# A change to a kernel

A Trainium2 kernel in raw Bass. Each change is traced through the code before it is run; then its result is given, and at the end why.

## The inputs

From the reference program:

~~~python
kernel_name = 'mk_gps_d1_gnn_r8_44b1e4'
~~~

The reference program's inputs, by name, type and shape:

~~~text
x: float32 [1250, 512]
src: int32 [40000]
dst: int32 [40000]
edge_attr_20: float32 [40000, 20]
edge_attr_3: float32 [40000, 3]
edge_weight: float32 [40000]
L0_gnn_W_in2f_s: float32 [128, 128]
L0_gnn_W_in2f_v: float32 [128, 128]
L0_gnn_Wf1: float32 [20, 128]
L0_gnn_bf1: float32 [128]
L0_gnn_Wf2: float32 [128, 768]
L0_gnn_bf2: float32 [768]
L0_gnn_W1_s: float32 [256, 128]
L0_gnn_W1_v: float32 [256, 128]
L0_gnn_W2_s: float32 [128, 128]
L0_gnn_W2_v: float32 [128, 128]
L0_mix_Wq: float32 [512, 512]
L0_mix_Wk: float32 [512, 512]
L0_mix_Wv: float32 [512, 512]
L0_mix_Wo: float32 [512, 512]
L0_mix_bo: float32 [512]
L0_ffn_Ins_tk: float32 [1, 16, 512]
L0_ffn_gate_w: float32 [512, 8]
L0_ffn_expert_w: float32 [8, 512, 512]
L0_ffn_expert_b: float32 [8, 512]
L0_ffn_gamma_w: float32 [8, 512]
L0_ffn_beta_w: float32 [8, 512, 512]
L0_ffn_rmod_w: float32 [512, 8]
~~~

## The kernel

This version passes the check below. Parts that the changes do not touch are left out, as marked.

~~~python
from contextlib import ExitStack
import numpy as np
import concourse.bass as bass
from concourse import mybir
F32 = mybir.dt.float32
F32R = mybir.dt.float32r
BF16 = mybir.dt.bfloat16
I32 = mybir.dt.int32
ALU = mybir.AluOpType
ACT = mybir.ActivationFunctionType
AX_X = mybir.AxisListType.X
ds = bass.ds
# ... lines 13 to 55 left out
def gps_layer(nc, x, src, dst, edge_attr_20, edge_attr_3, edge_weight, W_in2f_s, W_in2f_v, Wf1, bf1, Wf2, bf2,
# ... lines 57 to 62 left out
    NB = 10
# ... lines 64 to 97 left out
    with ctx:
# ... lines 99 to 104 left out
        PS = ctx.enter_context(nc.psum_tensor("PS", [P, 8, 512], F32))
# ... lines 106 to 472 left out
        sv_psum, s_abs, s_ln, s_ready = sem("mixed_psum"), sem("s_abs"), sem("s_log"), sem("s_ready")
# ... lines 474 to 878 left out
        def _(act):
# ... lines 880 to 1013 left out
                if 0 <= t < NB and r == 2:
                    exp_q(t)
                if 0 <= t < NB and r == 4:
                    exp_k(t)
                if exists(i, c + 3):
                    log_part(i, c + 3)
                if exists(i, c + 4):
                    radial(i, c + 4)
                if 0 <= t < NB and r == 4:
                    copy_qT(t)
            bias_rows()
            table_rows(NB - 1)
            radial(0, 0)
            stage_f(2)
            values(NB - 2)
            log_part(0, 0)
            radial(0, 1)
            high(0, 0)
            stage_f(3)
            values(NB - 1)
            log_part(0, 1)
            radial(0, 2)
            stage_f(4)
            radial(0, 3)
            log_part(0, 2)
            for m in range(STEPS):
                filters(m // RING, m % RING)
            def direction_products(q):
                act.wait_ge(g_ready, q + 1)
                for t in range(tiles_in(q)):
                    if q >= MBS:
                        act.wait_ge(summed, tiles(q - MBS) + min(t + 1, tiles_in(q - MBS)))
                    for k in range(3):
                        last = a.activation(message_slot(q)[:, t, k:k + 5:4, :], GB[q % GBS][:, t, 0:k + 3:k + 2, :],
                                            ACT.Copy, scale=record_slot(q)[:, t, 4 * C + k:4 * C + k + 1])
                    last.then_inc(pc_ready, 1)
            for q in range(GROUPS):
                direction_products(q)
            def evac_sums(t):
                act.wait_ge(aT_psum, t + 1)
                if t >= 2:
                    act.wait_ge(sv_psum, t - 1)
                for b in range(2):
                    last = a.activation(AT[:, t % 2, 4 * b:4 * b + 4, 0:NT],
                                        PS[:, 4 * (t % 2) + b, 0:4 * NT].rearrange("p (k n) -> p k n", n=NT), ACT.Copy)
                last.then_inc(aT_ready, 1)
            def ssp_part(t):
                h = t % 2
                act.wait_ge(sv_psum, t + 1)
                if t >= 2:
                    act.wait_ge(s_ready, t - 1)
                a.activation(sz[:, h, 0:NT], PS[:, 4 * h + 2, 0:NT], ACT.Abs).then_inc(s_abs, 1)
                act.wait_ge(s_abs, 2 * t + 1)
                a.activation(sz[:, h, 0:NT], sz[:, h, 0:NT], ACT.Exp, scale=-1.0).then_inc(s_abs, 1)
                act.wait_ge(s_abs, 2 * t + 2)
                a.activation(sz[:, h, 0:NT], sz[:, h, 0:NT], ACT.Ln, bias=half[:, 0:1], scale=0.5).then_inc(s_ln, 1)
            def inverse_std(t):
                act.wait_ge(var2_ready, t + 1)
                r, w, v = rstd[0:NT, t:t + 1], newton[0:NT, t:t + 1], var_eps[0:NT, t:t + 1]
                a.activation(r, v, ACT.Ln).then_inc(std2_step, 1)
                act.wait_ge(std2_step, 5 * t + 1)
                a.activation(r, r, ACT.Exp, scale=-0.5).then_inc(std2_step, 1)
                act.wait_ge(std2_step, 5 * t + 2)
                a.activation(w, r, ACT.Copy, scale=r).then_inc(std2_step, 1)
                act.wait_ge(std2_step, 5 * t + 3)
                a.activation(w, w, ACT.Copy, scale=v).then_inc(std2_step, 1)
                act.wait_ge(std2_step, 5 * t + 4)
                a.activation(w, w, ACT.Copy, scale=-0.5, bias=1.5).then_inc(std2_step, 1)
                act.wait_ge(std2_step, 5 * t + 5)
                a.activation(r, r, ACT.Copy, scale=w).then_inc(rstd2_ready, 1)
            def split_high(e):
                act.wait_ge(we_in[e][0], we_in[e][1] + 16)
                part = slice(e * KD * OUT, (e + 1) * KD * OUT)
                a.activation(we_high[:, part], WR[:, part], ACT.Copy).then_inc(we_split_h, 1)
            def copy_xT(t):
                act.wait_ge(xfT_psum, t + 1)
                if t >= 2:
                    act.wait_ge(logit_psum, t - 1)
                a.activation(xT[:, t % 2, :, :], PS[:, 7, 0:KD * NT].rearrange("p (k n) -> p k n", k=KD), ACT.Copy)\
                    .then_inc(xT_copied, 1)
# ... lines 1094 to 1108 stand in the diff
                act.wait_ge(xg_psum, n + 1)
                if n >= 2:
                    act.wait_ge(eo_psum, n - 1)
                a.activation(xs_high[:, n % 2, :, :].rearrange("p k n -> p (k n)"), PS[:, n % 2, :], ACT.Copy)\
                    .then_inc(xs_ready, 1)
            def slot_result(n):
                act.wait_ge(eo_psum, n + 1)
                if n >= YBS:
                    act.wait_ge(y_out[n % YBS][0], y_out[n % YBS][1] + 16 * (n // YBS))
                a.activation(YB[:, n % YBS, :], PS[:, 2 + n % 2, :], ACT.Copy).then_inc(yb_ready, 1)
            slot_columns(0)
            for n in range(SLOTS):
                if n + 1 < SLOTS:
                    slot_columns(n + 1)
                slot_result(n)
                if n == SHIFT_SLOT:
                    act.wait_ge(shift_ready, 1)
                    a.activation(prob[0:NT], prob[0:NT], ACT.Exp).then_inc(prob_exp, 1)
                if n == COMB_SLOT:
                    for q, (t0, m) in enumerate(quads):
                        act.wait_ge(combT_psum, q + 1)
                        a.activation(comb_t[0:X8, t0:t0 + m, :],
                                     PS[0:X8, 4 + q, 0:m * NT].rearrange("p (t n) -> p t n", t=m),
                                     ACT.Copy).then_inc(combT_ready, 1)
        @block.vector
        def _(dve):
            v = nc.vector
            steps = [0]
            def step(ins):
                steps[0] += 1
                ins.then_inc(dve_step, 1)
                dve.wait_ge(dve_step, steps[0])
            def statistics(ts, part):
                dve.wait_ge(x_in[part], 32)
                for t in ts:
                    last = v.bn_stats(stats[0:NT, t, :], X[0:NT, t, :])
                step(last)
                for t in ts:
                    last = v.bn_aggr(aggr[0:NT, t, :], stats[0:NT, t, :])
                step(last)
                cols = slice(ts[0], ts[-1] + 1)
                v.tensor_scalar(var_eps[0:NT, cols], aggr[0:NT, cols, 1], EPS, None, ALU.add).then_inc(var_ready, 1)
                step(v.tensor_copy(mean[0:NT, cols], aggr[0:NT, cols, 0]))
            def inverse_root(ts, part):
                cols = slice(ts[0], ts[-1] + 1)
                dve.wait_ge(std_ready, part + 1)
                step(v.reciprocal(rstd[0:NT, cols], rstd[0:NT, cols]))
            def normal(t):
                if t >= XNS:
                    dve.wait_ge(xT_psum, t - XNS + 1)
                v.tensor_scalar(XN[0:NT, t % XNS, :], X[0:NT, t, :], mean[0:NT, t:t + 1], rstd[0:NT, t:t + 1],
                                ALU.subtract if t < 2 else ALU.add, ALU.mult).then_inc(xn_ready, 1)
            v.memset(eps_col, EPS)
            step(v.memset(half[:, 0:1], 0.5))
            statistics(range(0, 2), 0)
            inverse_root(range(0, 2), 0)
            normal(0)
            normal(1)
            def receiving_blocks():
                step(v.tensor_copy(srcf, srci))
                step(v.memset(srcf[REM:P, FULL:RC1], 1e6))
                step(v.tensor_scalar(tA, srcf, -float((NT - 1) // 2), 1.0 / NT, ALU.add, ALU.mult))
                step(v.tensor_scalar(tB, tA, 1.5 * 2.0 ** 23, None, ALU.add))
                step(v.tensor_scalar(bkt, tB, -1.5 * 2.0 ** 23, None, ALU.add))
                v.scalar_tensor_tensor(meta[:, 0:RC1, 3], bkt, -float(NT), srcf, ALU.mult, ALU.add)
                step(v.memset(rnk, 0.0))
            def count_block(t):
                mask = block_mask[t]
                step(v.tensor_scalar(mask, bkt, float(t), None, ALU.is_equal))
                step(v.tensor_tensor_scan(tB, ones[:, 0:RC1], mask, 0.0, ALU.mult, ALU.add))
                v.tensor_copy(cnt[:, t:t + 1], tB[:, RC1 - 1:RC1]).then_inc(counts_ready, 1)
                step(v.tensor_tensor(tC, mask, tB, ALU.mult))
                step(v.tensor_tensor(rnk, rnk, tC, ALU.add))
            def block_bases():
                dve.wait_ge(counts_psum, 1)
                step(v.tensor_scalar(pref, PS[:, 7, 0:NB], -1.0, None, ALU.add))
                v.tensor_copy(tot, PS[:, 7, NB:2 * NB]).then_inc(counts_read, 1)
                dve.wait_ge(counts_read, 1)
                step(v.tensor_scalar(ints[:, 0:NB], tot, float(P - 1), None, ALU.add))
                step(v.tensor_scalar(ints[:, 0:NB], ints[:, 0:NB], P.bit_length() - 1, None, ALU.arith_shift_right))
# ... lines 1189 to 1483 left out
                v.tensor_tensor(p[:, :, 4, :], p[:, :, 4, :], p[:, :, 6, :], ALU.add).then_inc(dot_sum, 1)
            def message_d(q):
                n = tiles_in(q)
                vec = GB[q % GBS][:, 0:n, 2:5, :]
                v.tensor_tensor(vec, vec, record_slot(q)[:, :, 2 * C:3 * C].unsqueeze(2).to_broadcast([P, n, 3, C]),
                                ALU.mult).then_inc(d_ready, 1)
            def message_b(q):
                m = message_slot(q)
                dve.wait_ge(dot_sum, 2 * q + 2)
                if q >= MBS:
                    dve.wait_ge(summed, tiles(q - MBS + 1))
                v.tensor_tensor(m[:, :, 3, :], m[:, :, 4, :], record_slot(q)[:, :, 3 * C:4 * C], ALU.mult)\
                    .then_inc(b_ready, 1)
            def flush(r, q):
                c = table_entry(RUN[r])
                word = dve.value_load(goff[0:1, c:c + 1], min_val=0, max_val=(NB - 1) * MSG)
                dve.wait_ge(summed, tiles(q + 1))
                if r:
                    dve.wait_ge(flushed, r)
                dst_ap = acc[0:NT, ds(word, MSG)]
                b = 2 * (r % PSS)
                v.tensor_tensor(dst_ap, dst_ap, PS[0:NT, b:b + 2, :].rearrange("p b n -> p (b n)"), ALU.add)\
                    .then_inc(flushed, 1)
            def messages(q):
                dot_first(q)
                dot_second(q)
                message_d(q)
                message_b(q)
            mixing_weights()
            zero_sums(0)
            for n in range(NB):
                if n < 4:
                    zero_sums(2 * n + 1)
                    zero_sums(2 * n + 2)
                elif n == 4:
                    zero_sums(ZERO_PARTS - 1)
                add_mix(n)
                if n == 6:
                    for c in range(RING):
                        dve.wait_ge(scattered[c], landed(c))
                    dve.wait_ge(empty_scattered, 16 * (NCOL - LOOPED))
                    dve.wait_ge(acc_zero, ZERO_PARTS)
                    scalar_parts(0)
                    for t in range(TPQ):
                        onehot_of(0, t)
                elif n == 7:
                    scalar_parts(1)
                elif n == 8:
                    messages(0)
                    for t in range(TPQ):
                        onehot_of(1, t)
            scalar_parts(2)
            messages(1)
            for t in range(TPQ):
                onehot_of(2, t)
            assert not any(FLUSHED_IN[:3])
            for q in range(3, FLUSH_END):
                new, old = q < GROUPS, q <= GROUPS
                if new:
                    scalar_parts(q)
                    onehot_of(q, 0)
                if old:
                    dot_first(q - 1)
                if old:
                    dot_second(q - 1)
                if new:
                    onehot_of(q, 1)
                if old:
                    message_d(q - 1)
                if new:
                    onehot_of(q, 2)
                if old:
                    message_b(q - 1)
                if new:
                    onehot_of(q, 3)
                for r in FLUSHED_IN[q]:
                    flush(r, LAST_GROUP[r])
            def activate(t):
                dve.wait_ge(s_ln, t + 1)
                if t >= 2:
# ... lines 1564 to 1573 stand in the diff
                step(v.bn_stats(stats[0:NT, t, :], X[0:NT, t, :]))
                step(v.bn_aggr(aggr[0:NT, t, :], stats[0:NT, t, :]))
                v.tensor_scalar(var_eps[0:NT, t:t + 1], aggr[0:NT, t, 1:2], EPS, None, ALU.add).then_inc(var2_ready, 1)
            def normal2(t):
                dve.wait_ge(rstd2_ready, t + 1)
                v.tensor_scalar(XF[0:NT, t, 0:D], X[0:NT, t, :], aggr[0:NT, t, 0:1], rstd[0:NT, t:t + 1], ALU.subtract,
                                ALU.mult).then_inc(xf_ready, 1)
            def read_logits(t):
                dve.wait_ge(logit_psum, t + 1)
                v.scalar_tensor_tensor(raw_logits[0:NT, :], gate_sum[0:NT, :], aggr[0:NT, t, 0:1],
                                       PS[0:NT, logit_bank, logit_at:logit_at + X8], ALU.mult, ALU.add)\
                    .then_inc(logit_read, 1)
                dve.wait_ge(logit_read, t + 1)
                step(v.scalar_tensor_tensor(lg[0:NT, t, :], raw_logits[0:NT, :], rstd[0:NT, t:t + 1], rgam[0:NT, :],
                                            ALU.mult, ALU.add))
            def choose(b):
                t0, n = batches[b]
                ts = slice(t0, t0 + n)
                mine = lg[0:NT, ts, :].unsqueeze(3).to_broadcast([NT, n, X8, X8])
                others = lg[0:NT, ts, :].unsqueeze(2).to_broadcast([NT, n, X8, X8])
                more, same = cmp_a[0:NT, 0:n], cmp_b[0:NT, 0:n]
                v.tensor_tensor(more, others, mine, ALU.is_gt)
                step(v.tensor_tensor(same, others, mine, ALU.is_equal))
                step(v.tensor_tensor(same, same, tie[0:NT].unsqueeze(1).to_broadcast([NT, n, X8, X8]), ALU.mult))
                step(v.tensor_tensor(more, more, same, ALU.add))
                step(v.reduce_sum(rank[0:NT, ts, :], more, AX_X))
                step(v.tensor_scalar(sel[0:NT, ts, :], rank[0:NT, ts, :], 2.0, None, ALU.is_lt))
                if b == 0:
                    dve.wait_ge(tables, 1)
                for t in range(t0, t0 + n):
                    last = v.tensor_tensor(cum[0:NT, t + 1, :], cum[0:NT, t, :], sel[0:NT, t, :], ALU.add)
                    if t + 1 < t0 + n:
                        step(last)
                last.then_inc(sel_ready, 1)
                for k in range(2):
                    last = v.tensor_scalar(pick[0:NT, k, ts, :], rank[0:NT, ts, :], float(1 - k), None, ALU.is_equal)
                step(last)
                step(v.tensor_tensor(picked[0:NT, 1, ts, :], pick[0:NT, 1, ts, :],
                                     own0[0:NT, :].unsqueeze(1).to_broadcast([NT, n, X8]), ALU.mult))
                step(v.reduce_sum(XF[0:NT, ts, D + 1], picked[0:NT, 1, ts, :], AX_X))
            def rows_of(dest, ts, n):
                both = picked[0:NT, :, ts, :]
                step(v.tensor_tensor(both, pick[0:NT, :, ts, :],
                                     place[0:NT, ts, :].unsqueeze(1).to_broadcast([NT, 2, n, X8]), ALU.mult))
                step(v.reduce_sum(rowf[0:NT, :, ts], both, AX_X))
                return v.tensor_copy(dest[0:NT, :, ts], rowf[0:NT, :, ts])
            def places(b):
                t0, n = batches[b]
                ts = slice(t0, t0 + n)
                dve.wait_ge(place_psum, b + 1)
                step(v.tensor_tensor(place[0:NT, ts, :],
                                     PS[0:NT, place_bank[b], 0:n * X8].rearrange("p (t e) -> p t e", t=n),
                                     region0[0:NT, :].unsqueeze(1).to_broadcast([NT, n, X8]), ALU.add))
                rows_of(xrow, ts, n).then_inc(rows_ready, 1)
            def slot_tables():
                dve.wait_ge(total_psum, 1)
                step(v.tensor_copy(etot, PS[:, total_bank, 0:X8]))
                step(v.tensor_scalar(ints[:, 0:X8], etot, float(P - 1), None, ALU.add))
                step(v.tensor_scalar(ints[:, 0:X8], ints[:, 0:X8], P.bit_length() - 1, None, ALU.arith_shift_right))
                step(v.tensor_copy(eslot, ints[:, 0:X8]))
                step(v.tensor_scalar(eslot, eslot, 1.0, -1.0, ALU.max, ALU.add))
                v.scalar_tensor_tensor(elast, etot, -1.0, region0, ALU.add, ALU.add)
                flags = listed.rearrange("p (j e) -> p j e", e=X8)
                step(v.tensor_tensor(flags, eslot.unsqueeze(1).to_broadcast([P, ROUNDS, X8]),
                                     round_no.unsqueeze(2).to_broadcast([P, ROUNDS, X8]), ALU.is_ge))
                step(v.tensor_tensor_scan(places_to, ones[:, 0:LISTED], listed, 0.0, ALU.mult, ALU.add))
                step(v.tensor_tensor(slot_after, slot_no.unsqueeze(2).to_broadcast([P, MORE, LISTED]),
                                     places_to.unsqueeze(1).to_broadcast([P, MORE, LISTED]), ALU.is_ge))
                step(v.reduce_sum(slot_place, slot_after, AX_X))
                step(v.tensor_scalar(slot_round, slot_place, 1.0 / X8, -(X8 - 1.0) / (2.0 * X8), ALU.mult, ALU.add))
                step(v.tensor_scalar(slot_round, slot_round, 1.5 * 2.0 ** 23, None, ALU.add))
                step(v.tensor_scalar(slot_round, slot_round, -1.5 * 2.0 ** 23, None, ALU.add))
                v.scalar_tensor_tensor(slot_pos, slot_round, float(P), slot_pos, ALU.mult, ALU.add)
                step(v.scalar_tensor_tensor(slot_e, slot_round, -float(X8), slot_place, ALU.mult, ALU.add))
                v.tensor_scalar(slot_word, slot_e, float(KD * OUT), None, ALU.mult)
                v.tensor_scalar(slot_own, slot_e, float(P), None, ALU.mult)
                step(v.tensor_scalar(slot_e, slot_e, float(REGION), None, ALU.mult))
                v.tensor_tensor(slot_a, slot_pos, slot_e, ALU.add)
                step(v.tensor_tensor(slot_cmp, slot_e.unsqueeze(2).to_broadcast([P, MORE, X8]),
                                     region0.unsqueeze(1).to_broadcast([P, MORE, X8]), ALU.is_equal))
                step(v.tensor_tensor(slot_x, slot_cmp, elast.unsqueeze(1).to_broadcast([P, MORE, X8]), ALU.mult))
                step(v.reduce_sum(slot_b, slot_x, AX_X))
                v.tensor_tensor(slot_blank, slot_blank, slot_a, ALU.subtract)
                step(v.tensor_tensor(slot_b, slot_a, slot_b, ALU.is_gt))
                step(v.tensor_tensor(slot_blank, slot_blank, slot_b, ALU.mult))
                v.tensor_tensor(slot_row, slot_a, slot_blank, ALU.add).then_inc(slots_ready, 1)
            def shifted_logits():
                step(v.reduce_max(st1[0:NT, :], lg[0:NT], AX_X))
                v.tensor_tensor(prob[0:NT], lg[0:NT], st1[0:NT, :].unsqueeze(2).to_broadcast([NT, NB, X8]), ALU.subtract)\
                    .then_inc(shift_ready, 1)
            def mixture():
                over_e = st1[0:NT, :].unsqueeze(2).to_broadcast([NT, NB, X8])
                dve.wait_ge(prob_exp, 1)
                step(v.reduce_sum(st1[0:NT, :], prob[0:NT], AX_X))
                step(v.reciprocal(st1[0:NT, :], st1[0:NT, :]))
                step(v.tensor_tensor(prob[0:NT], prob[0:NT], over_e, ALU.mult))
                v.tensor_tensor(comb[0:NT], prob[0:NT], sel[0:NT], ALU.mult).then_inc(comb_ready, 1)
                step(v.tensor_tensor(prob[0:NT], prob[0:NT], gam8[0:NT, :].unsqueeze(1).to_broadcast([NT, NB, X8]),
                                     ALU.mult))
                step(v.tensor_tensor(picked[0:NT], pick[0:NT],
                                     prob[0:NT].unsqueeze(1).to_broadcast([NT, 2, NB, X8]), ALU.mult))
                step(v.reduce_sum(cgk[0:NT], picked[0:NT], AX_X))
            def split_low(e):
                dve.wait_ge(we_split_h, e + 1)
                part = slice(e * KD * OUT, (e + 1) * KD * OUT)
                v.tensor_tensor(we_low[:, part], WR[:, part], we_high[:, part].bitcast(F32), ALU.subtract)\
                    .then_inc(we_split_l, 1)
            def slot_low(n):
                dve.wait_ge(xs_ready, n + 1)
                if n >= 2:
                    dve.wait_ge(eo_psum, n - 1)
                v.tensor_tensor(xs_low[:, n % 2, :, :].rearrange("p k n -> p (k n)"), PS[:, n % 2, :],
                                xs_high[:, n % 2, :, :].rearrange("p k n -> p (k n)").bitcast(F32), ALU.subtract)\
                    .then_inc(xl_ready, 1)
            def slot_tokens(n):
                own = float(P * n) if n < X8 else slot_own[:, n - X8:n - X8 + 1]
                dve.wait_ge(*slot_in(n))
                v.scalar_tensor_tensor(token_row[:, n:n + 1], XG[:, n % XGS, D + 1:D + 2], own, XG[:, n % XGS, D:D + 1],
                                       ALU.is_equal, ALU.add).then_inc(token_ready, 1)
            def add_bias(t):
                dve.wait_ge(bias_psum, t + 1)
                if t < EARLY_ADDED:
                    dve.wait_ge(final, 2 * t + 2)
                v.tensor_tensor(X[0:NT, t, :], X[0:NT, t, :], PS[0:NT, 4 + t % 4, :], ALU.add).then_inc(bias_added, 1)
            def add_rows(t):
                dve.wait_ge(yg_in[t % YGS][0], yg_in[t % YGS][1] + 32 * (t // YGS + 1))
                if t >= EARLY_ADDED:
                    dve.wait_ge(bias_added, t + 1)
                for k in range(2):
                    if k:
# ... lines 1704 to 1717 stand in the diff
                        places(b)
                for b in range(len(batches)):
                    if t == PLACED[b] - 1:
                        choose(b)
            slot_tables()
            split_low(0)
            for n in range(SLOTS):
                slot_low(n)
                slot_tokens(n)
                if n + 1 < X8:
                    split_low(n + 1)
                elif n == SHIFT_SLOT - 1:
                    shifted_logits()
                elif n == SHIFT_SLOT + 2:
                    mixture()
                elif n in ADD_SLOTS:
                    add_rows(ADD_SLOTS.index(n))
            for t in range(EARLY_ADDED, NB):
                for b in range(NB):
                    if max(EARLY_ADDED, b - BIAS_LEAD) == t:
                        add_bias(b)
                add_rows(t)
        @block.tensor
        def _(pe):
            te = nc.tensor
            idn = ident[0:NT, 0:NT]
            pe.wait_ge(consts, 1)
            def transpose_x(t):
                pe.wait_ge(xn_ready, t + 1)
                if t >= 2:
                    pe.wait_ge(xT_ready, t - 1)
                for k in range(KD):
                    src_ap = XN[0:NT, t % XNS, 0:C] if k == 0 else XN[0:NT, t % XNS, C + k - 1:D:3]
                    last = te.transpose(PS[:, t % 2, k * NT:(k + 1) * NT], src_ap, idn)
                last.then_inc(xT_psum, 1)
            transpose_x(0)
            transpose_x(1)
            def table_product(t):
                pe.wait_ge(xT_ready, t + 1)
                if t == 0:
                    pe.wait_ge(wsv_in, 32)
                else:
                    pe.wait_ge(tab_ready, t)
                for k in range(KD):
                    last = te.matmul(PS[0:NT, 2, k * C:(k + 1) * C], XTQ[:, t, k, :], wsv[:, min(k, 1), :],
                                     start=True, stop=True)
                last.then_inc(tab_psum, 1)
            def value_product(t):
                if t == 0:
                    pe.wait_ge(wqkv_in[2], 32)
                elif t >= 2:
                    pe.wait_ge(v_ready, t - 1)
                for k in range(KD):
                    last = te.matmul(PS[0:NT, 3 + t % 2, :], XTQ[:, t, k, :], WV[:, k, :], start=(k == 0),
                                     stop=(k == KD - 1))
                last.then_inc(v_psum, 1)
            for t in range(NB - 1):
                if t == 2:
                    transpose_x(2)
                table_product(t)
                if t >= 2:
                    transpose_x(t + 1)
                if t < NB - 2:
                    value_product(t)
                if t == COUNT_TILE:
                    pe.wait_ge(counts_ready, NB)
                    te.matmul(PS[:, 7, 0:NB], ltri[:, :], cnt, start=True, stop=True)
                    te.matmul(PS[:, 7, NB:2 * NB], ones[:, 0:P], cnt, start=True, stop=True).then_inc(counts_psum, 1)
            def query(t, k):
                if k == 0 and t == 0:
                    pe.wait_ge(wqkv_in[0], 32)
                elif k == 0:
                    pe.wait_ge(qT_ready, t)
                last = te.matmul(PS[0:NT, 6, :], XTQ[:, t, k, :], WQ[:, k, :], start=(k == 0), stop=(k == KD - 1))
                if k == KD - 1:
                    last.then_inc(q_psum, 1)
            def key(t, k):
                if k == 0 and t == 0:
                    pe.wait_ge(wqkv_in[1], 32)
                    pe.wait_ge(router_mix_read, 3)
# ... lines 1798 to 1966 left out
            pe.wait_ge(fT_ready, STEPS)
            pe.wait_ge(w_act, STEPS)
            pe.wait_ge(w_dve, STEPS * (STEP - 1))
            def sums(q):
                runs = run_of_tile(q)
                pe.wait_ge(onehot, tiles(q + 1))
                pe.wait_ge(d_ready, q + 1)
                for t, (r, n) in enumerate(runs):
                    if n == 0 and r >= PSS:
                        pe.wait_ge(flushed, r - PSS + 1)
                    elif n == 0 and r == PSS - 1:
                        pe.wait_ge(mix_added, NB)
                    te.matmul(PS[0:NT, 2 * (r % PSS), :], OH[q % OHS][:, t, 0:NT],
                              GB[q % GBS][:, t, 1:5, :].rearrange("p k n -> p (k n)"),
                              start=(n == 0), stop=(n == SIZES[RUN[r][0]] - 1))
                pe.wait_ge(b_ready, q + 1)
                for t, (r, n) in enumerate(runs):
                    te.matmul(PS[0:NT, 2 * (r % PSS) + 1, :], OH[q % OHS][:, t, 0:NT],
                              message_slot(q)[:, t, 0:4, :].rearrange("p k n -> p (k n)"),
                              start=(n == 0), stop=(n == SIZES[RUN[r][0]] - 1)).then_inc(summed, 1)
            for q in range(GROUPS):
                sums(q)
            def transpose_sums(t):
                if t >= 2:
                    pe.wait_ge(aT_ready, t - 1)
                if t - 4 in PLACED:
                    pe.wait_ge(rows_ready, PLACED.index(t - 4) + 1)
                for k in range(8):
                    last = te.transpose(PS[:, 4 * (t % 2) + k // 4, (k % 4) * NT:(k % 4 + 1) * NT],
                                        acc[0:NT, t * MSG + k * C:t * MSG + (k + 1) * C], idn)
                last.then_inc(aT_psum, 1)
            def first_mixing(t):
                h, bank = t % 2, 4 * (t % 2) + 2
                pe.wait_ge(aT_ready, t + 1)
                if t >= 2:
                    pe.wait_ge(s_ready, t - 1)
                    pe.wait_ge(x1_ready, t - 1)
                for k in range(2):
                    te.matmul(PS[:, bank, 0:NT], w1s[:, k, :], AT[:, h, 7 * k, 0:NT], start=(k == 0), stop=(k == 1))
                for i in range(3):
                    for k in range(2):
                        last = te.matmul(PS[0:NT, bank, (1 + i) * C:(2 + i) * C], AT[:, h, 4 - 3 * k + i, 0:NT],
                                         w1v[:, k, :], start=(k == 0), stop=(k == 1))
                last.then_inc(sv_psum, 1)
            def second_mixing(t):
                pe.wait_ge(s_ready, t + 1)
                if t:
                    pe.wait_ge(x1_ready, t)
                te.matmul(PS[0:NT, 3, 0:C], S1[:, t % 2, 0:NT], w2s[:, :], start=True, stop=True).then_inc(g_psum, 1)
            def transpose_x1(t):
                pe.wait_ge(x1_ready, t + 1)
                if t:
                    pe.wait_ge(xT_copied, t)
                    pe.wait_ge(logit_read, t)
                for k in range(KD):
                    last = te.transpose(PS[:, 7, k * NT:(k + 1) * NT], X[0:NT, t, k * P:(k + 1) * P], idn)
                last.then_inc(xfT_psum, 1)
            def router_logits(t):
                pe.wait_ge(xT_copied, t + 1)
                for k in range(KD):
                    last = te.matmul(PS[0:NT, logit_bank, logit_at:logit_at + X8], xT[:, t % 2, k, :], gate[:, k, :],
                                     start=(k == 0), stop=(k == KD - 1))
                last.then_inc(logit_psum, 1)
            def earlier_choices(b):
                t0, n = batches[b]
                pe.wait_ge(sel_ready, b + 1)
                pe.wait_ge(aT_ready, min(PLACED[b] + 3, NB))
                if b:
                    pe.wait_ge(rows_ready, b)
                chosen, passed = [x[0:NT, t0:t0 + n, :].rearrange("p t e -> p (t e)") for x in (sel, cum)]
                te.matmul(PS[0:NT, place_bank[b], 0:n * X8], ltri[0:NT, 0:NT], chosen, start=True, stop=False)
                te.matmul(PS[0:NT, place_bank[b], 0:n * X8], ones[0:NT, 0:NT], passed, start=False, stop=True)\
                    .then_inc(place_psum, 1)
                if b == len(batches) - 1:
                    pe.wait_ge(xT_copied, NB)
                    pe.wait_ge(logit_read, NB)
                    te.matmul(PS[:, total_bank, 0:X8], ones[0:NT, 0:P], cum[0:NT, NB, :], start=True, stop=True)\
                        .then_inc(total_psum, 1)
            pe.wait_ge(flushed, RUNS)
            transpose_sums(0)
# ... lines 2047 to 2062 stand in the diff
            def slot_transposes(n):
                pe.wait_ge(*slot_in(n))
                if n >= 2:
                    pe.wait_ge(xl_ready, n - 1)
                for k in range(KD):
                    last = te.transpose(PS[:, n % 2, k * P:(k + 1) * P], XG[:, n % XGS, k * P:(k + 1) * P], ident[:, :])
                last.then_inc(xg_psum, 1)
            def slot_product(n):
                if n < X8:
                    word = n * KD * OUT
                    pe.wait_ge(we_split_h, n + 1)
                else:
                    pe.wait_ge(slots_ready, 1)
                    word = pe.value_load(slot_word[0:1, n - X8:n - X8 + 1], min_val=0, max_val=(X8 - 1) * KD * OUT)
                wh, wl = [w[:, ds(word, KD * OUT)].rearrange("p (k n) -> p k n", k=KD) for w in (we_high, we_low)]
                if n >= 2:
                    pe.wait_ge(yb_ready, n - 1)
                terms = [(xs_high, wh, k) for k in range(KD)] + [(xs_high, wl, k) for k in range(KD)]
                terms += [(xs_low, wh, k) for k in range(KD)]
                for j, (x, w, k) in enumerate(terms):
                    if j == 0:
                        pe.wait_ge(xs_ready, n + 1)
                    elif j == KD and n < X8:
                        pe.wait_ge(we_split_l, n + 1)
                    elif j == 2 * KD:
                        pe.wait_ge(xl_ready, n + 1)
                    last = te.matmul(PS[:, 2 + n % 2, :], x[:, n % 2, k, :], w[:, k, :], start=(j == 0),
                                     stop=(j == len(terms) - 1))
                last.then_inc(eo_psum, 1)
            slot_transposes(0)
            for n in range(SLOTS):
                if n + 1 < SLOTS:
                    slot_transposes(n + 1)
                slot_product(n)
                if n == COMB_SLOT:
                    pe.wait_ge(comb_ready, 1)
                    for u in range(NB):
                        last = te.transpose(PS[0:X8, 4 + u // 4, (u % 4) * NT:(u % 4 + 1) * NT], comb[0:NT, u, :], idn)
                        if u % 4 == 3 or u == NB - 1:
                            last.then_inc(combT_psum, 1)
            pe.wait_ge(combT_ready, 3)
            for t in range(NB):
                if t >= 4:
                    pe.wait_ge(bias_added, t - 3)
                te.matmul(PS[0:NT, 4 + t % 4, :], comb_t[0:X8, t, :], bb[0:X8, :], start=True, stop=True)\
                    .then_inc(bias_psum, 1)
_INS = ["x", "src", "dst", "edge_attr_20", "edge_attr_3", "edge_weight", "L0_gnn_W_in2f_s", "L0_gnn_W_in2f_v",
        "L0_gnn_Wf1", "L0_gnn_bf1", "L0_gnn_Wf2", "L0_gnn_bf2", "L0_gnn_W1_s", "L0_gnn_W1_v", "L0_gnn_W2_s",
        "L0_gnn_W2_v", "L0_mix_Wq", "L0_mix_Wk", "L0_mix_Wv", "L0_mix_Wo", "L0_mix_bo", "L0_ffn_Ins_tk",
        "L0_ffn_gate_w", "L0_ffn_expert_w", "L0_ffn_expert_b", "L0_ffn_gamma_w", "L0_ffn_beta_w", "L0_ffn_rmod_w"]
def kernel(**inputs):
    import concourse.bacc as bacc
    from concourse.bass_utils import run_bass_kernel_spmd
    nc = bacc.Bacc("TRN2", target_bir_lowering=False, num_devices=1)
    arrays, args = {}, []
    for name in _INS:
        a = np.ascontiguousarray(inputs[name])
        arrays[f"in_{name}"] = a
        args.append(nc.dram_tensor(f"in_{name}", a.shape, mybir.dt.from_np(a.dtype), kind="ExternalInput").ap())
    shape = tuple(np.shape(inputs["x"]))
    args.append(nc.dram_tensor("out_0", shape, F32, kind="ExternalOutput").ap())
    gps_layer(nc, *args)
    return run_bass_kernel_spmd(nc, [arrays], core_ids=[0]).results[0]["out_0"]
~~~

## The check

Each version is built for the chip and then run in the instruction-level simulator with its race detector on. The run must end, and the outputs must be finite and agree with the reference within bounds. A version can fail by a data race, a semaphore race, a deadlock, NaN or inf, wrong values, a read of memory that it has not written, or a refusal by the build. The simulator fills memory that was never written with NaN and refuses most reads of bytes that still belong to an earlier tile.

## Change 1, to the kernel above

~~~diff
--- before.py
+++ after.py
@@ -1094,15 +1094,15 @@
             act.wait_ge(summed, NCOL)
             evac_sums(0)
             evac_sums(1)
-            ssp_part(0)
             for t in range(NB + 1):
+                if t < NB:
+                    ssp_part(t)
+                if t >= 1:
+                    copy_xT(t - 1)
                 if t + 2 < NB:
                     evac_sums(t + 2)
-                if t >= 1:
-                    inverse_std(t - 1)
-                    copy_xT(t - 1)
-                if t + 1 < NB:
-                    ssp_part(t + 1)
+                if t < NB:
+                    inverse_std(t)
             for e in range(X8):
                 split_high(e)
             def slot_columns(n):
@@ -1564,10 +1564,11 @@
                     dve.wait_ge(g_psum, t - 1)
                 v.scalar_tensor_tensor(S1[:, t % 2, 0:NT], PS[:, 4 * (t % 2) + 2, 0:NT], 0.0, sz[:, t % 2, 0:NT],
                                        ALU.max, ALU.add).then_inc(s_ready, 1)
-            def add_gnn(t):
+            def add_vectors(t):
                 xi = X[0:NT, t, C:D].rearrange("p (c i) -> p c i", i=3)
                 dve.wait_ge(sv_psum, t + 1)
                 v.tensor_tensor(xi, xi, PS[0:NT, 4 * (t % 2) + 2, C:D].rearrange("p (i c) -> p c i", i=3), ALU.add)
+            def add_scalars(t):
                 dve.wait_ge(g_psum, t + 1)
                 v.tensor_tensor(X[0:NT, t, 0:C], X[0:NT, t, 0:C], PS[0:NT, 3, 0:C], ALU.add).then_inc(x1_ready, 1)
                 dve.wait_ge(x1_ready, t + 1)
@@ -1704,14 +1705,15 @@
                         dve.wait_ge(final, 2 * t + 1)
                     v.scalar_tensor_tensor(X[0:NT, t, :], token_rows(t)[0:NT, k * D:(k + 1) * D], cgk[0:NT, k, t:t + 1], X[0:NT, t, :],
                                            ALU.mult, ALU.add).then_inc(final, 1)
-            activate(0)
             for t in range(NODE_STEPS):
                 if t < NB:
-                    add_gnn(t)
-                if t + 1 < NB:
-                    activate(t + 1)
+                    add_vectors(t)
                 if 1 <= t < NB + 1:
                     normal2(t - 1)
+                if t < NB:
+                    activate(t)
+                    add_scalars(t)
+                if 1 <= t < NB + 1:
                     read_logits(t - 1)
                 for b in range(len(batches)):
                     if t == PLACED[b]:
@@ -2047,16 +2049,16 @@
             transpose_sums(1)
             first_mixing(0)
             for t in range(NODE_STEPS):
+                if 1 <= t < NB + 1:
+                    transpose_x1(t - 1)
                 if t + 2 < NB:
                     transpose_sums(t + 2)
-                if t + 1 < NB:
-                    first_mixing(t + 1)
-                if 1 <= t < NB + 1:
-                    transpose_x1(t - 1)
                 if t < NB:
                     second_mixing(t)
                 if 1 <= t < NB + 1:
                     router_logits(t - 1)
+                if t + 1 < NB:
+                    first_mixing(t + 1)
                 for b in range(len(batches)):
                     if t == PLACED[b]:
                         earlier_choices(b)
~~~

### Trace

1. The hunks, in order.
 - ACT loop: `ssp_part(t)`, `copy_xT(t - 1)`, `evac_sums(t + 2)`, `inverse_std(t)` replace evac(t+2), inverse_std(t-1), copy_xT(t-1), ssp_part(t+1). It touches banks 0/1/4/5, 2/6 and 7, and `sz`, `AT`, `xT`, `rstd`.
 - DVE definitions: `add_gnn` becomes `add_vectors` (bank 2 or 6, X columns C:D) and `add_scalars` (bank 3, X columns 0:C, statistics).
 - DVE loop: add_vectors(t), normal2(t-1), activate(t), add_scalars(t), read_logits(t-1). `activate(0)` before the loop is gone.
 - PE loop: transpose_x1(t-1), transpose_sums(t+2), second_mixing(t), router_logits(t-1), first_mixing(t+1), then choices.

2. Does the first trip complete? `first_mixing(0)` needs aT_ready 1, from evac_sums(0), and raises sv_psum to 1. ACT ssp_part(0) gives s_ln 1. DVE add_vectors(0) passes on sv_psum 1, activate(0) on s_ln 1, giving s_ready 1. PE has issued transpose_sums(2) (needs aT_ready 1), and second_mixing(0) gives g_psum 1. add_scalars(0) gives x1_ready 1 and var2_ready 1. ACT evac_sums(2) has aT_psum 3 and sv_psum 1, and inverse_std(0) has var2_ready 1. PE first_mixing(1) needs aT_ready 2. Every wait has an earlier producer.

3. Middle trip, t=5. PE transpose_x1(4) needs x1_ready 5, xT_copied 4 and logit_read 4. Those are add_scalars(4), copy_xT(3) and read_logits(3), all in trip 4 of their engines. read_logits(3) needs logit_psum 4, from router_logits(3) in PE trip 4. transpose_sums(7) needs aT_ready 6, from evac_sums(5) in ACT trip 3. DVE normal2(4) needs rstd2_ready 5, from inverse_std(4) at the end of ACT trip 4; that follows evac_sums(6), fed by transpose_sums(6) in PE trip 4. activate(5) needs ssp_part(5), which needs sv_psum 6, raised at the end of PE trip 4. No cycle forms.

4. Last trips and the choices. At t=9 first_mixing(10) is skipped; second_mixing(9) and add_scalars(9) run. At t=10 transpose_x1(9), copy_xT(9), router_logits(9), normal2(9) and read_logits(9) run. For batch b with p=PLACED[b], `earlier_choices` needs aT_ready min(p+3, NB), for p+2 < NB from evac_sums(p+2) in ACT trip p, fed by transpose_sums(p+2) earlier in PE trip p, and otherwise from evac_sums(NB-1) in an earlier trip. The values of PLACED are left out, but the relation holds for any p with trips in range. Deadlock is closed.

5. Buffers reused by parity. `sz`: ssp_part(t) waits s_ready t-1, so activate(t-2) has read it. `S1`: activate(t) waits g_psum t-1. `AT`: evac_sums(t) waits sv_psum t-1. `xT`: copy_xT(t) waits logit_psum t-1. Each wait travels with its function, so the reorder keeps them.

6. PE writes against readers. Bank 3: second_mixing(t) waits x1_ready t, so add_scalars(t-1) has finished. Banks 2/6: first_mixing(t) waits s_ready t-1 and x1_ready t-1; the latter comes after add_vectors(t-2) on the in-order DVE. Banks 0/1/4/5: transpose_sums(t) waits aT_ready t-1. Bank 7: transpose_x1(t) waits xT_copied t and logit_read t. The assignment of `logit_bank` is left out; its order against copy_xT holds through these waits and the wait of router_logits(t) for xT_copied t+1.

7. Are the statistics taken on complete rows? bn_stats(t) follows `dve.wait_ge(x1_ready, t + 1)`, raised by the 0:C add, which now stands after activate(t); the C:D add is two or more DVE instructions earlier. The two adds write disjoint columns. normal2(t-1) and read_logits(t-1) use column t-1 of `aggr` and `rstd`, while trip t writes column t. `raw_logits` is consumed under a step. Values hold.

8. Is the semaphore arithmetic unique? `s_abs` runs 2t+1, 2t+2 and `std2_step` 5t+1 to 5t+5, each raised only by ACT in the order of t. x1_ready still rises once per tile. No semaphore race appears.

9. What ordered ACT and DVE as readers of the mixing bank? ssp_part(t) does `act.wait_ge(sv_psum, t + 1)` and reads `PS[:, 4 * h + 2, 0:NT]`. add_vectors(t) does `dve.wait_ge(sv_psum, t + 1)` and reads `PS[0:NT, 4 * (t % 2) + 2, C:D]`. Before, activate(t) stood ahead of add_gnn(t): its `dve.wait_ge(s_ln, t + 1)` meant the Abs read had finished, because s_ln follows `s_abs`. Now add_vectors(t) comes first, and s_ln t+1 is awaited only afterwards.

10. Can another wait restore that order? For t=0, DVE has waited only for sv_psum 1; ACT has no wait on anything add_vectors(0) raises. For t=5, ssp_part(5) waits s_ready 4, which is activate(3); add_vectors(5) follows read_logits(3) and read_logits(4), which imply ACT copy_xT(4) at most, and that follows ssp_part(4), not ssp_part(5). So at every tile the Abs of bank 2 or 6 and the vector add on the same bank are unordered, released by the same increment. Both cover partitions from 0, hence the same quadrants.

11. Does a read against a read count? The columns differ (0:NT against C:D), and no byte is written by both. The Trainium skill's "PSUM — Partial Sum Buffer" states that two engines on one bank and quadrant collide even when both only read and the columns are disjoint, and that readers then mostly get wrong data. The bytes themselves stay race-free, so a detector that needs a write would accept the pair; the printed lines do not settle which rule it applies.

12. Weighing: deadlock, reuse, values and counts close. The one unclosed place is the unordered ACT and DVE access to bank 4*(t%2)+2, present for all ten tiles and newly opened by moving add_vectors ahead of the s_ln wait. The forecast is a PSUM bank conflict reported as a data race, with real doubt over whether two reads are reported.

Verdict before the run: it fails with a data race (chance of passing: 45 in 100).

### Result

The version failed with a data race.

~~~text
PsumBankConflict: PSUM bank conflict (core 0): Activation READ(PS) and the earlier DVE READ(PS) both use PSUM bank 2, partitions 0-31, and nothing orders them: the earlier instruction is DVE instruction #1702 and engine Activation is only synchronized with DVE instructions through #1701.
Prior Instruction I-13831 : DVE TensorTensor wait:S[mixed_psum]>=1 out=[dt.float32@X_set+128:[[5120, 125], [1, 384]]] in=[dt.float32@X_set+128:[[5120, 125], [1, 384]], dt.float32@PS_set+1152:[[4096, 125], [1, 128], [128, 3]]] op=AluOpType.add 
Current Instruction I-9146 : ACT Activation wait:S[mixed_psum]>=1 out=[dt.float32@RR_set+3072:[[44224, 128], [1, 125]]] in=[dt.float32@PS_set+1024:[[4096, 128], [1, 125]], 0, 1, 0] func=ActivationFunctionType.Abs  update:S[s_abs]++1
  F
~~~

## Trying a fix

Steps 9 and 10 found this fault. The message shows t=0: DVE #1702 reads bank 2 at 1152, the Activation Abs at 1024, both on mixed_psum>=1. A repair must order the Abs before `add_vectors`; waiting for `s_abs` 2t+1 does this without `s_ln`.

~~~diff
--- before.py
+++ after.py
@@ -1566,4 +1566,5 @@
                                        ALU.max, ALU.add).then_inc(s_ready, 1)
             def add_vectors(t):
+                dve.wait_ge(s_abs, 2 * t + 1)
                 xi = X[0:NT, t, C:D].rearrange("p (c i) -> p c i", i=3)
                 dve.wait_ge(sv_psum, t + 1)
~~~

The count 2t+1 is reached only when Abs(t) completes, so the vector add follows it on banks 2 and 6. Exp's uncounted increment is ordered after the counted one by ACT's own wait, so no semaphore race arises. `ssp_part(t)` needs only `sv_psum` t+1 and older DVE results, so no cycle forms. Banks 3 and 7 keep their waits. The left-out bank assignments and an unseen second conflict remain the risk. Chance of passing: 88 in 100.

The patched version passed the check.

The pass confirms that waiting for `s_abs` 2t+1 orders the two readers of banks 2 and 6; the patched version was not run on a chip. The patch cures the fault. The vector add can no longer overlap the `Abs`, nor the ACT work that must complete before it: for t of at least 1, `inverse_std(t - 1)` stands ahead of `ssp_part(t)`, so the add now follows it too. The add need not wait for Exp or Ln of its own tile. "A repair must order the Abs before `add_vectors`" is too strong: the reverse order, with ACT waiting for the add, would also separate them.

## Why change 1 failed

The deciding rule is the one in the PSUM page of the Trainium skill: two engines may not overlap on one bank and quadrant, reads against reads included. Before the change, `activate(t)` stood first, and its `dve.wait_ge(s_ln, t + 1)` could be met only after the `Abs` had completed. By that page an actual overlap on the chip raises `PSUM_COLLISION` and mostly gives the readers wrong data; the failing version was not run there.

The trace in hindsight. The forecast before the run was right and by the true cause: steps 9 and 10 decided it. Step 10 has three false statements. "add_vectors(5) follows read_logits(3) and read_logits(4)", implying "copy_xT(4) at most": `read_logits(4)` runs in trip 5 after `add_vectors(5)`, so the latest is `read_logits(3)`, implying `copy_xT(3)`, which also follows `ssp_part(4)` in ACT trip 4; `activate(4)` implies `ssp_part(4)` as well. It is also false that `copy_xT(4)` follows "ssp_part(4), not ssp_part(5)": it stands in ACT trip 5, after `ssp_part(5)`, so had `read_logits(4)` really preceded `add_vectors(5)`, the two reads would have been ordered. "DVE has waited only for sv_psum 1" is also false as worded, since DVE had earlier waits such as `summed`, though none covers this `Abs`. The conclusion stands. The result settles step 11's doubt: the checker reports two reads on disjoint columns. Steps 4 and 6 touch left-out values of `PLACED` and `logit_bank`, but rest on relations that hold without them.

To carry over. When a PSUM access is moved ahead of a wait on another engine, check whether that wait also kept the two engines' accesses to one bank and quadrant apart, reads against reads included. A shared wait on the producing matmul does not order its two readers, even on disjoint columns.
